# A change to a kernel

A Trainium2 kernel in Tile for eight cores. Each change is traced through the code before it is run; then its result is given, and at the end why.

## The inputs

From the reference program:

~~~python
kernel_name = 'mk_macaron_d1_jaxref_r8_359144'
~~~

The reference program's inputs, by name, type and shape, before any split over the cores:

~~~text
L0_attn_x: bfloat16 [2, 1024, 128]
L0_attn_Wq: bfloat16 [16, 128, 64]
L0_attn_Wk: bfloat16 [16, 128, 64]
L0_attn_Wv: bfloat16 [16, 128, 64]
L0_attn_Wo: bfloat16 [1024, 128]
L0_attn_gamma: bfloat16 [128]
L0_attn_beta: bfloat16 [128]
L0_ffn_shared_w1: bfloat16 [512, 128]
L0_ffn_shared_b1: bfloat16 [512]
L0_ffn_shared_w2: bfloat16 [128, 512]
L0_ffn_shared_b2: bfloat16 [128]
L0_ffn_router_w: bfloat16 [8, 128]
L0_ffn_router_b: bfloat16 [8]
L0_ffn_spec_w1: bfloat16 [8, 512, 128]
L0_ffn_spec_b1: bfloat16 [8, 512]
L0_ffn_spec_w2: bfloat16 [8, 128, 512]
L0_ffn_spec_b2: bfloat16 [8, 128]
~~~

## The kernel

This version passes the check below.

~~~python
from contextlib import ExitStack
from concourse import mybir, bass
F32 = mybir.dt.float32
BF = mybir.dt.bfloat16
U32 = mybir.dt.uint32
AF = mybir.ActivationFunctionType
OP = mybir.AluOpType
ENG = mybir.EngineType
GROUPS = [list(range(8))]
ALL = ("core_a", "core_b", "hbm")
def input_shard_spec():
    return {
        "L0_attn_x": (None, ALL, None),
        "L0_attn_Wq": (ALL, None, None),
        "L0_attn_Wk": (ALL, None, None),
        "L0_attn_Wv": (ALL, None, None),
        "L0_attn_Wo": (ALL, None),
    }
def kernel(tc, ins, outs):
    nc = tc.nc
    PS = bass.MemoryType.PSUM
    with (
        tc.tile_pool(name="const", bufs=1) as cp,
        tc.tile_pool(name="hbuf", bufs=4) as hp,
        tc.tile_pool(name="pbuf", bufs=4) as pp,
        tc.tile_pool(name="ps", bufs=2, space=PS) as ps_s,
        tc.tile_pool(name="pw", bufs=2, space=PS) as ps_w,
        tc.tile_pool(name="po", bufs=2, space=PS) as ps_o,
        tc.manual_schedule(engines={ENG.PE, ENG.Activation, ENG.DVE, ENG.Pool, ENG.SP}),
    ):
        Kernel(nc, tc, ins, outs, cp, hp, pp, ps_s, ps_w, ps_o).run()
class Kernel:
    def __init__(self, nc, tc, ins, outs, cp, hp, pp, ps_s, ps_w, ps_o):
        self.nc, self.tc, self.ins, self.out = nc, tc, ins, outs[0]
        self.cp, self.hp, self.pp, self.ps_s, self.ps_w, self.ps_o = cp, hp, pp, ps_s, ps_w, ps_o
        self.uid = 0
    def T(self, shape, dt, name):
        self.uid += 1
        return self.cp.tile(shape, dt, name=f"{name}_{self.uid}")
    def loads(self):
        nc, ins, T = self.nc, self.ins, self.T
        self.x0 = T([128, 2, 128], BF, "x0")
        nc.scalar.dma_start(out=self.x0[:], in_=ins["L0_attn_x"].rearrange("b p d -> p b d"))
        w1_s, w2_s = ins["L0_ffn_shared_w1"], ins["L0_ffn_shared_w2"]
        w1_e, w2_e = ins["L0_ffn_spec_w1"], ins["L0_ffn_spec_w2"]
        self.w1raw, self.w2 = [None] * 9, [None] * 9
        def tr1(lo, hi):
            t = T([128, (hi - lo) * 512], BF, "w1T")
            src = w1_s[:, :] if lo == 0 else w1_e[lo - 1 : hi - 1].rearrange("e f d -> (e f) d")
            nc.sync.dma_start_transpose(out=t[:], in_=src)
            for e in range(lo, hi):
                self.w1raw[e] = t[:, (e - lo) * 512 : (e - lo + 1) * 512]
        def tr2(lo, hi):
            t = T([128, 4, (hi - lo) * 128], BF, "w2T")
            src = w2_s[:, :] if lo == 0 else w2_e[lo - 1 : hi - 1].rearrange("e d f -> (e d) f")
            nc.sync.dma_start_transpose(out=t[:], in_=src)
            for e in range(lo, hi):
                self.w2[e] = t[:, :, (e - lo) * 128 : (e - lo + 1) * 128]
        self.w1p = T([128, 9, 512], BF, "w1p")
        self.rw = T([8, 128], BF, "rw")
        self.rb = T([8, 1], BF, "rb")
        self.zero = T([128, 512], BF, "zero")
        nc.vector.memset(self.zero[:], 0.0)
        self.b2 = T([128, 128], BF, "b2")
        nc.vector.memset(self.b2[:], 0.0)
        tr1(0, 1)
        nc.scalar.dma_start(out=self.rw[:], in_=ins["L0_ffn_router_w"][:, :])
        nc.scalar.dma_start(out=self.rb[:], in_=ins["L0_ffn_router_b"].rearrange("(e o) -> e o", o=1))
        tr2(0, 1)
        nc.gpsimd.dma_start(out=self.w1p[127:128, 0, :], in_=ins["L0_ffn_shared_b1"].rearrange("(o f) -> o f", o=1))
        nc.gpsimd.dma_start(out=self.w1p[127:128, 1:9, :], in_=ins["L0_ffn_spec_b1"].rearrange("(o e) f -> o e f", o=1))
        nc.gpsimd.dma_start(out=self.b2[0:8, :], in_=ins["L0_ffn_spec_b2"][:, :])
        nc.gpsimd.dma_start(out=self.b2[8:9, :], in_=ins["L0_ffn_shared_b2"].rearrange("(o d) -> o d", o=1))
        for lo, hi in ((1, 3), (3, 6), (6, 9)):
            tr1(lo, hi)
            tr2(lo, hi)
        self.wq, self.wk, self.wv = (T([128, 2, 64], BF, n) for n in ("wq", "wk", "wv"))
        self.wo = T([128, 128], BF, "wo")
        nc.sync.dma_start(out=self.wq[:], in_=ins["L0_attn_Wq"].rearrange("h d e -> d h e"))
        nc.sync.dma_start(out=self.wk[:], in_=ins["L0_attn_Wk"].rearrange("h d e -> d h e"))
        nc.sync.dma_start(out=self.wv[:], in_=ins["L0_attn_Wv"].rearrange("h d e -> d h e"))
        nc.sync.dma_start(out=self.wo[:], in_=ins["L0_attn_Wo"][:, :])
        self.gam, self.bet = T([128, 128], BF, "gam"), T([128, 128], BF, "bet")
        nc.sync.dma_start(out=self.gam[:], in_=ins["L0_attn_gamma"].rearrange("(o d) -> o d", o=1).to_broadcast([128, 128]))
        nc.sync.dma_start(out=self.bet[:], in_=ins["L0_attn_beta"].rearrange("(o d) -> o d", o=1).to_broadcast([128, 128]))
    def consts(self):
        nc, T = self.nc, self.T
        self.ident = T([128, 128], BF, "ident")
        nc.vector.memset(self.ident[:], 0.0)
        self.amat = T([128, 128], BF, "amat")
        nc.vector.memset(self.amat[:], 0.0)
        self.mhalf = T([128, 2], F32, "mhalf")
        nc.vector.memset(self.mhalf[:], -0.5)
        self.vaug = [T([128, 8, 2, 65], BF, f"vaug{b}") for b in range(2)]
        self.xnb = [T([128, 128], BF, f"xnb{b}") for b in range(2)]
        self.combp = [T([128, 128], BF, f"combp{b}") for b in range(2)]
        for b in range(2):
            nc.vector.memset(self.xnb[b][:, 127:128], 1.0)
            nc.vector.memset(self.combp[b][:], 0.0)
            nc.vector.memset(self.combp[b][:, 8:9], 1.0)
        i = self.ident[:]
        a = self.amat[:]
        nc.gpsimd.affine_select(out=a, in_=a, pattern=[[0, 128]], compare_op=OP.not_equal, fill=-1.0, base=-127, channel_multiplier=1)
        nc.gpsimd.affine_select(out=a, in_=a, pattern=[[-1, 128]], compare_op=OP.not_equal, fill=1.0, base=0, channel_multiplier=1)
        nc.gpsimd.affine_select(out=i, in_=i, pattern=[[-1, 128]], compare_op=OP.not_equal, fill=1.0, base=0, channel_multiplier=1)
        self.iota8 = T([128, 2, 2, 8], F32, "iota8")
        nc.gpsimd.iota(self.iota8[:], pattern=[[0, 4], [1, 8]], base=0, channel_multiplier=0, allow_small_or_imprecise_dtypes=True)
        for b in range(2):
            nc.gpsimd.memset(self.vaug[b][:, :, :, 64:65], 1.0)
        warm = T([128, 1], F32, "warm")
        nc.scalar.activation(warm[:], self.mhalf[:, 0:1], AF.Gelu_apprx_tanh)
    def router(self):
        nc, T = self.nc, self.T
        rwf, r127 = T([8, 128], F32, "rwf"), T([8, 1], F32, "r127")
        nc.vector.tensor_copy(r127[:], self.rw[:, 127:128])
        nc.vector.tensor_scalar(rwf[:], self.rw[:], r127[:], None, op0=OP.subtract)
        nc.vector.tensor_copy(rwf[:, 127:128], self.rb[:])
        rhl = T([8, 2, 128], BF, "rhl")
        nc.vector.tensor_copy(rhl[:, 0, :], rwf[:])
        nc.vector.tensor_tensor(rhl[:, 1, :], rwf[:], rhl[:, 0, :], op=OP.subtract)
        self.rhl = rhl
    def router_T(self):
        nc, T, rhl = self.nc, self.T, self.rhl
        prt = self.ps_w.tile([128, 2, 8], BF, name="prt", tag="w")
        for k in range(2):
            nc.tensor.transpose(prt[:, k, :], rhl[:, k, :], self.ident[0:8, 0:8])
        self.rT = T([128, 2, 8], BF, "rT")
        nc.vector.tensor_copy(self.rT[:], prt[:])
        nc.vector.tensor_scalar_mul(self.b2[0:8, :], self.b2[0:8, :], 2.0)
    def rstd(self, srcs, eps):
        nc, T = self.nc, self.T
        n = len(srcs)
        mv = T([128, n, 2], F32, "mv")
        for i, s in enumerate(srcs):
            st = T([128, 6], F32, "st")
            nc.vector.bn_stats(st[:], s)
            nc.vector.bn_aggr(mv[:, i, :], st[:])
        rs = T([128, n], F32, "rs")
        ve = T([128, n], F32, "ve")
        nc.vector.tensor_scalar_add(ve[:], mv[:, :, 1], eps)
        nc.gpsimd.tensor_tensor(rs[:], ve[:], self.mhalf[:, 0:n], op=OP.pow)
        return [(mv[:, i, 0:1], rs[:, i : i + 1]) for i in range(n)]
    def normal(self, out, src, m):
        self.nc.vector.tensor_scalar(out, src, m[0], m[1], op0=OP.subtract, op1=OP.mult)
    def transposed(self, src, out):
        pt = self.ps_w.tile([128, 128], BF, name="pt", tag="w")
        self.nc.tensor.transpose(pt[:], src, self.ident[:])
        self.nc.vector.tensor_copy(out, pt[:])
    def logits(self, xnT, n):
        nc, T = self.nc, self.T
        pl = self.ps_w.tile([128, n, 8], F32, name="pl", tag="w")
        m8, ix = T([128, n, 8], F32, "m8"), T([128, n, 8], U32, "ix")
        for i in range(n):
            for k in range(2):
                nc.tensor.matmul(pl[:, i, :], lhsT=xnT[:, i * 128 : (i + 1) * 128], rhs=self.rT[:, k, :], start=(k == 0), stop=(k == 1))
        lg = T([128, n, 8], F32, "lg")
        nc.vector.tensor_copy(lg[:], pl[:])
        for i in range(n):
            nc.vector.max(m8[:, i, :], lg[:, i, :])
            nc.vector.max_index(ix[:, i, :], m8[:, i, :], lg[:, i, :])
        ixf, df = T([128, n, 2], F32, "ixf"), T([128, n], F32, "df")
        nc.vector.tensor_tensor(df[:], m8[:, :, 0], m8[:, :, 1], op=OP.subtract)
        nc.vector.tensor_copy(ixf[:], ix[:, :, 0:2])
        eq = T([128, n, 2, 8], F32, "eq")
        wide = ixf[:].rearrange("p n (k o) -> p n k o", o=1).to_broadcast([128, n, 2, 8])
        nc.vector.tensor_tensor(eq[:], self.iota8[:, 0:n], wide, op=OP.is_equal)
        return df, eq
    def gate_weights(self, df, eq, n, halves, by_exp):
        nc, T = self.nc, self.T
        th, gw = T([128, n], F32, "th"), T([128, n, 2], F32, "gw")
        if by_exp:
            e1 = T([128, n], F32, "e1")
            nc.scalar.activation(th[:], df[:], AF.Exp, scale=-1.0)
            nc.vector.tensor_scalar(e1[:], th[:], 2.0, 2.0, op0=OP.mult, op1=OP.add)
            nc.vector.reciprocal(gw[:, :, 0], e1[:])
            nc.vector.tensor_tensor(gw[:, :, 1], gw[:, :, 0], th[:], op=OP.mult)
        else:
            nc.scalar.activation(th[:], df[:], AF.Tanh, scale=0.5)
            nc.vector.tensor_scalar(gw[:, :, 0], th[:], 0.25, 0.25, op0=OP.mult, op1=OP.add)
            nc.vector.tensor_scalar(gw[:, :, 1], th[:], -0.25, 0.25, op0=OP.mult, op1=OP.add)
        comb = T([128, n, 8], F32, "comb")
        cTs = {}
        wide = gw[:].rearrange("p n (k o) -> p n k o", o=1).to_broadcast([128, n, 2, 8])
        nc.vector.tensor_tensor(eq[:], eq[:], wide, op=OP.mult)
        nc.vector.tensor_tensor(comb[:], eq[:, :, 0, :], eq[:, :, 1, :], op=OP.add)
        for i, b in enumerate(halves):
            nc.gpsimd.tensor_copy(self.combp[b][:, 0:8], comb[:, i, :])
        return {b: comb[:, i, :] for i, b in enumerate(halves)}
    def gate_transposes(self, halves):
        nc = self.nc
        out = {}
        for b in halves:
            cT = self.T([128, 128], BF, "cT")
            self.transposed(self.combp[b][:], cT[:])
            out[b] = cT
        return out
    def warm(self, n):
        if n:
            pz = self.ps_s.tile([128, 512], F32, name="pz", tag="s")
            for _ in range(n):
                self.nc.tensor.matmul(pz[:], lhsT=self.zero[:, 0:128], rhs=self.zero[:], start=True, stop=True)
    def prep(self, e, on_act):
        nc = self.nc
        pw = self.ps_w.tile([128, 512], F32, name="pw", tag="w")
        nc.tensor.matmul(pw[:], lhsT=self.amat[:], rhs=self.w1raw[e], start=True, stop=True)
        if on_act:
            nc.scalar.copy(self.w1p[0:127, e, :], pw[0:127, :])
        else:
            nc.vector.tensor_copy(self.w1p[0:127, e, :], pw[0:127, :])
    def up(self, es, xnT, n):
        ph = self.ps_s.tile([128, 4 * len(es), n], F32, name="ph", tag="s")
        for k, e in enumerate(es):
            for c in range(4):
                self.nc.tensor.matmul(ph[:, 4 * k + c, :], lhsT=self.w1p[:, e, c * 128 : (c + 1) * 128], rhs=xnT, start=True, stop=True)
        return ph
    def gelu(self, ph, es, n):
        hb = self.hp.tile([128, 4 * len(es), n], BF, name="hb", tag="h")
        self.nc.scalar.activation(hb[:], ph[:], AF.Gelu_apprx_tanh)
        return hb
    def down(self, hb, es, halves, cT, comb, src, acc):
        nc = self.nc
        py = self.ps_o.tile([128, len(es), len(halves), 128], F32, name="py", tag="o")
        for k, e in enumerate(es):
            for i, b in enumerate(halves):
                for c in range(4):
                    nc.tensor.matmul(py[:, k, i, :], lhsT=hb[:, 4 * k + c, i * 128 : (i + 1) * 128], rhs=self.w2[e][:, c, :], start=(c == 0), stop=(c == 3 and e > 0))
                if e == 0:
                    nc.tensor.matmul(py[:, k, i, :], lhsT=cT[b][:], rhs=self.b2[:], start=False, stop=True)
        for k, e in enumerate(es):
            for i, b in enumerate(halves):
                if e == 0:
                    nc.vector.scalar_tensor_tensor(acc[b], py[:, k, i, :], 0.5, src[b], op0=OP.mult, op1=OP.add)
                else:
                    nc.vector.scalar_tensor_tensor(acc[b], py[:, k, i, :], comb[b][:, e - 1 : e], acc[b], op0=OP.mult, op1=OP.add)
    def ffn1(self, open_collective):
        T = self.T
        both = [0, 1]
        src = {b: self.x0[:, b, :] for b in both}
        xnT = T([128, 256], BF, "xnT1")
        self.warm(8)
        self.prep(0, True)
        self.warm(4)
        ms = self.rstd([src[0], src[1]], 1e-5)
        self.prep(1, True)
        self.router()
        for b in both:
            self.normal(self.xnb[b][:, 0:127], src[b][:, 0:127], ms[b])
        self.prep(2, True)
        self.router_T()
        for b in both:
            self.transposed(self.xnb[b][:], xnT[:, b * 128 : (b + 1) * 128])
        h = {}
        up = lambda e: self.up([e], xnT[:], 256)
        p0, p1 = up(0), up(1)
        df, eq = self.logits(xnT[:], 2)
        h[0] = self.gelu(p0, [0], 256)
        comb = self.gate_weights(df, eq, 2, both, False)
        self.cc = open_collective()
        h[1] = self.gelu(p1, [1], 256)
        acc = T([128, 2, 128], F32, "x1")
        self.x1 = {b: acc[:, b, :] for b in both}
        dn = lambda es, hv, hb: self.down(hb, es, hv, cT, comb, src, self.x1)
        self.prep(3, False)
        p2 = up(2)
        h[2] = self.gelu(p2, [2], 256)
        self.prep(4, False)
        cT = self.gate_transposes(both)
        dn([0], both, h[0])
        p = up(3)
        self.prep(5, False)
        dn([1], both, h[1])
        h[3] = self.gelu(p, [3], 256)
        p = up(4)
        dn([2], both, h[2])
        h[4] = self.gelu(p, [4], 256)
        self.prep(6, True)
        p = up(5)
        self.prep(7, False)
        dn([3], both, h[3])
        h[5] = self.gelu(p, [5], 256)
        pa = self.up([6, 7], xnT[:, 0:128], 128)
        self.prep(8, False)
        dn([4], both, h[4])
        ha = self.gelu(pa, [6, 7], 128)
        pb = self.up([8], xnT[:, 0:128], 128)
        hb = self.gelu(pb, [8], 128)
        dn([5], both, h[5])
        pc = self.up([6, 7], xnT[:, 128:256], 128)
        dn([6, 7], [0], ha)
        hc = self.gelu(pc, [6, 7], 128)
        pd = self.up([8], xnT[:, 128:256], 128)
        dn([8], [0], hb)
        hd = self.gelu(pd, [8], 128)
        self.ln2(0)
        dn([6, 7], [1], hc)
        self.ln2_send(0)
        dn([8], [1], hd)
        self.ln2(1)
        self.ln2_send(1)
        for b in both:
            self.x1b[b] = T([128, 128], F32, "x1b")
            self.nc.gpsimd.tensor_tensor(self.x1b[b][:], self.x1[b], self.bet[:], op=OP.add)
    def ln2(self, b):
        (m,) = self.rstd([self.x1[b]], 1e-5)
        self.xn2[b] = self.T([128, 128], BF, "xn2")
        self.normal(self.xn2[b][:], self.x1[b], m)
    def ln2_send(self, b):
        s = self.T([128, 128], BF, "xsend")
        self.transposed(self.xn2[b][:], s[:])
        n = self.cc.remote_dma_broadcast_einops(self.xa[b][:], s[:], remote_sem=self.cc.sems[b], repeat="R p f -> S p R f")
        self.cc.wait_inc(self.cc.sems[b], n, acquire=[self.xa[b][:]])
    def qkv(self, b, half, what, on_act=False):
        nc = self.nc
        xT = self.xa[b][:].rearrange("p r t -> p (r t)")
        sl = slice(half * 512, (half + 1) * 512)
        copy = nc.scalar.copy if on_act else nc.vector.tensor_copy
        if what in "qk":
            w, dst = (self.wq, self.qT[b]) if what == "q" else (self.wk, self.kT[b])
            pq = self.ps_w.tile([128, 512], F32, name="pq", tag="w")
            nc.tensor.matmul(pq[:], lhsT=w[:].rearrange("p h e -> p (h e)"), rhs=xT[:, sl], start=True, stop=True)
            copy(dst[:, sl], pq[:])
        else:
            pv = self.ps_w.tile([128, 4, 128], F32, name="pv", tag="w")
            for i in range(4):
                t0 = half * 4 + i
                nc.tensor.matmul(pv[:, i, :], lhsT=xT[:, t0 * 128 : (t0 + 1) * 128], rhs=self.wv[:].rearrange("p h e -> p (h e)"), start=True, stop=True)
            copy(self.vaug[b][:, half * 4 : half * 4 + 4, :, 0:64], pv[:].rearrange("p i (h e) -> p i h e", h=2))
    def scores(self, b, u):
        j, t0, t1 = u
        nc = self.nc
        js = slice(j * 128, (j + 1) * 128)
        s = self.ps_s.tile([128, 2, 512], F32, name="s", tag="s")
        for i in range(t0, t1):
            for h in range(2):
                hs = slice(h * 64, (h + 1) * 64)
                k = i - t0
                nc.tensor.matmul(s[:, h, k * 128 : (k + 1) * 128], lhsT=self.kT[b][hs, i * 128 : (i + 1) * 128], rhs=self.qT[b][hs, js], start=True, stop=True)
        return s
    def probs(self, u, s):
        j, t0, t1 = u
        nc, n = self.nc, t1 - t0
        p = self.pp.tile([128, 2, n * 128], BF, name="p", tag="P")
        nc.scalar.activation(p[:], s[:, :, 0 : n * 128], AF.Exp, scale=0.125)
        if t1 == j + 1:
            d = p[:, :, (n - 1) * 128 : n * 128]
            nc.gpsimd.affine_select(out=d, in_=d, pattern=[[0, 2], [1, 128]], compare_op=OP.is_ge, fill=0.0, base=0, channel_multiplier=-1)
        return p
    def av(self, b, u, p):
        j, t0, t1 = u
        nc = self.nc
        if j % 2 == 0 and t0 == 0:
            self.o = self.ps_o.tile([128, 2, 2, 65], F32, name="o", tag="o")
        for h in range(2):
            for i in range(t0, t1):
                k = i - t0
                nc.tensor.matmul(self.o[:, j % 2, h, :], lhsT=p[:, h, k * 128 : (k + 1) * 128], rhs=self.vaug[b][:, i, h, :], start=(j % 2 == 0 and h == 0 and i == 0), stop=(j % 2 == 1 and h == 1 and i == j))
    def norm(self, b, m):
        nc, o = self.nc, self.o
        rz = self.T([128, 2, 2], F32, "rz")
        nc.vector.reciprocal(rz[:], o[:, :, :, 64])
        ob = self.T([128, 2, 2, 64], BF, "ob")
        nc.vector.tensor_tensor(ob[:], o[:, :, :, 0:64], rz[:].rearrange("p a (h o) -> p a h o", o=1).to_broadcast([128, 2, 2, 64]), op=OP.mult)
        return ob
    def turn(self, ob):
        nc = self.nc
        pt = self.ps_w.tile([128, 2, 128], BF, name="pto", tag="w")
        for k in range(2):
            nc.tensor.transpose(pt[:, k, :], ob[:, k].rearrange("p h e -> p (h e)"), self.ident[:])
        oT = self.T([128, 2, 128], BF, "oT")
        nc.vector.tensor_copy(oT[:], pt[:])
        return oT
    def project(self, b, m, oT):
        nc = self.nc
        py = self.ps_w.tile([128, 2, 128], F32, name="pyo", tag="w")
        for k in range(2):
            nc.tensor.matmul(py[:, k, :], lhsT=oT[:, k, :], rhs=self.wo[:], start=True, stop=True)
        nc.vector.tensor_copy(self.ysend[b][:, 2 * m : 2 * m + 2, :], py[:])
    def send_y(self, b):
        n = self.cc.remote_dma_broadcast_einops(self.yr[b][:], self.ysend[b][:], remote_sem=self.cc.sems[2 + b], rearrange="R P S F -> S P R F")
        self.cc.wait_inc(self.cc.sems[2 + b], n, acquire=[self.yr[b][:]])
    def attention(self, b, fillers):
        units = []
        for j in range(8):
            units += [(j, 0, j + 1)] if j < 4 else [(j, 0, 4), (j, 4, j + 1)]
        n = len(units)
        S = {0: self.scores(b, units[0])}
        P = {}
        later = []
        for i in range(n + 1):
            if i < n:
                P[i] = self.probs(units[i], S[i])
            if i + 1 < n:
                S[i + 1] = self.scores(b, units[i + 1])
            for due in [x for x in later if x[0] <= i]:
                due[1]()
                later.remove(due)
            for f in fillers.get(i, []):
                f()
            if i >= 1:
                u = units[i - 1]
                self.av(b, u, P[i - 1])
                if u[0] % 2 == 1 and u[2] == u[0] + 1:
                    self.after_pair(b, u[0] // 2, i, later)
        return later
    def after_pair(self, b, m, i, later):
        ob = self.norm(b, m)
        cell = {}
        def one():
            cell["oT"] = self.turn(ob)
        def two():
            self.project(b, m, cell["oT"])
        later += [(i + 1, one), (i + 2, two)]
    def ysum(self, b):
        nc = self.nc
        py = self.ps_w.tile([128, 128], F32, name="pys", tag="w")
        for r in range(8):
            nc.tensor.matmul(py[:], lhsT=self.ident[:], rhs=self.yr[b][:, r, :], start=(r == 0), stop=(r == 7))
        y = self.T([128, 128], F32, "y")
        nc.vector.tensor_tensor(y[:], py[:], self.xn2[b][:], op=OP.add)
        return y
    def ln3(self, b, y):
        nc, T = self.nc, self.T
        (m,) = self.rstd([y[:]], 1e-3)
        yn = T([128, 128], F32, "yn")
        nc.vector.scalar_tensor_tensor(yn[:], y[:], m[0], self.gam[:], op0=OP.subtract, op1=OP.mult)
        self.x2[b] = T([128, 128], F32, "x2")
        nc.vector.scalar_tensor_tensor(self.x2[b][:], yn[:], m[1], self.x1b[b][:], op0=OP.mult, op1=OP.add)
    def ln4(self, b):
        (m,) = self.rstd([self.x2[b][:]], 1e-5)
        self.normal(self.xnb[b][:, 0:127], self.x2[b][:, 0:127], m)
    def ln4_T(self, b):
        self.xnT2[b] = self.T([128, 128], BF, "xnT2")
        self.transposed(self.xnb[b][:], self.xnT2[b][:])
    def finish(self, b):
        nc = self.nc
        osend = self.T([128, 128], BF, "osend")
        nc.vector.tensor_copy(osend[:], self.x3[b])
        n = self.cc.remote_dma_broadcast_einops(self.orec[b][:], osend[:], remote_sem=self.cc.sems[4 + b], repeat="R p f -> S p R f")
        self.cc.wait_inc(self.cc.sems[4 + b], n, acquire=[self.orec[b][:]])
        nc.sync.dma_start(out=self.out[b].rearrange("(r p) d -> p r d", p=128), in_=self.orec[b][:])
    EXPERTS = ([0, 1], [2, 3], [4, 5], [6, 7], [8])
    def run(self):
        T, tc = self.T, self.tc
        two = lambda shape, dt, name: [T(shape, dt, name + str(b)) for b in range(2)]
        self.xn2, self.x1b, self.x2, self.xnT2, self.x3 = ({} for _ in range(5))
        self.xa, self.yr, self.orec, self.ysend = (two([128, 8, 128], BF, n) for n in ("xa", "yr", "orec", "ysend"))
        self.qT, self.kT = two([128, 1024], BF, "qT"), two([128, 1024], BF, "kT")
        self.loads()
        self.consts()
        shared = [t[:] for t in self.xa + self.yr + self.orec]
        with ExitStack() as stack:
            self.ffn1(lambda: stack.enter_context(tc.collective(replica_groups=GROUPS, shared_outs=shared, sems=6)))
            for w, act in (("q", True), ("k", False), ("v", False)):
                self.qkv(0, 0, w, act)
            Q = lambda b, half, w: (lambda: self.qkv(b, half, w))
            later = self.attention(0, {0: [Q(0, 1, "q")], 1: [Q(0, 1, "k")], 2: [Q(0, 1, "v")], 6: [Q(1, 0, "q")], 8: [Q(1, 0, "k")], 10: [Q(1, 0, "v")]})
            st = {}
            def y0():
                st["y"] = self.ysum(0)
            def l3():
                self.ln3(0, st["y"])
            def lg():
                st["de"] = self.logits(self.xnT2[0][:], 1)
            def gw():
                st["comb"] = self.gate_weights(*st["de"], 1, [0], True)
            def gT():
                st["cT"] = self.gate_transposes([0])
            ends = [f for _, f in later]
            later = self.attention(
                1,
                {
                    0: [ends[0], Q(1, 1, "q")],
                    1: [ends[1], lambda: self.send_y(0), Q(1, 1, "k")],
                    2: [Q(1, 1, "v")],
                    5: [y0, l3],
                    6: [lambda: self.ln4(0)],
                    7: [lambda: self.ln4_T(0)],
                    8: [lg],
                    9: [gw],
                    11: [gT],
                },
            )
            comb, cT = st["comb"], st["cT"]
            es = self.EXPERTS
            xs = {0: self.x2[0][:]}
            self.x3[0] = T([128, 128], F32, "x3")[:]
            up = lambda b, k: self.up(es[k], self.xnT2[b][:], 128)
            ph = {0: up(0, 0)}
            later[0][1]()
            ph[1] = up(0, 1)
            later[1][1]()
            self.send_y(1)
            hb = {}
            for k in range(5):
                hb[k] = self.gelu(ph[k], es[k], 128)
                if k >= 1:
                    if k + 1 < 5:
                        ph[k + 1] = up(0, k + 1)
                    self.down(hb[k - 1], es[k - 1], [0], cT, comb, xs, self.x3)
            y1 = self.ysum(1)
            self.down(hb[4], es[4], [0], cT, comb, xs, self.x3)
            self.warm(8)
            self.ln3(1, y1)
            self.ln4(1)
            self.finish(0)
            self.ln4_T(1)
            xs[1] = self.x2[1][:]
            self.x3[1] = T([128, 128], F32, "x3")[:]
            ph = {0: up(1, 0)}
            df, eq = self.logits(self.xnT2[1][:], 1)
            ph[1] = up(1, 1)
            hb = {0: self.gelu(ph[0], es[0], 128)}
            comb = self.gate_weights(df, eq, 1, [1], False)
            cT = self.gate_transposes([1])
            for k in range(1, 5):
                hb[k] = self.gelu(ph[k], es[k], 128)
                if k + 1 < 5:
                    ph[k + 1] = up(1, k + 1)
                self.down(hb[k - 1], es[k - 1], [1], cT, comb, xs, self.x3)
            self.down(hb[4], es[4], [1], cT, comb, xs, self.x3)
            self.finish(1)
~~~

## The check

Each version is built for the chip and then run in the instruction-level simulator with its race detector on. The run must end, and the outputs must be finite and agree with the reference within bounds. A version can fail by a data race, a semaphore race, a deadlock, NaN or inf, wrong values, a read of memory that it has not written, or a refusal by the build. The simulator fills memory that was never written with NaN and refuses most reads of bytes that still belong to an earlier tile. Tile gives a tile its slot at its first write; tiles of one tag take their slots in the order in which the code first writes them, while other ready work may be reordered; a deadlock over slots is found when the kernel is built.

## Change 1, to the kernel above

~~~diff
--- before.py
+++ after.py
@@ -21,7 +21,7 @@
     PS = bass.MemoryType.PSUM
     with (
         tc.tile_pool(name="const", bufs=1) as cp,
-        tc.tile_pool(name="hbuf", bufs=4) as hp,
+        tc.tile_pool(name="hbuf", bufs=7) as hp,
         tc.tile_pool(name="pbuf", bufs=4) as pp,
         tc.tile_pool(name="ps", bufs=2, space=PS) as ps_s,
         tc.tile_pool(name="pw", bufs=2, space=PS) as ps_w,
@@ -66,14 +66,15 @@
         tr1(0, 1)
         nc.scalar.dma_start(out=self.rw[:], in_=ins["L0_ffn_router_w"][:, :])
         nc.scalar.dma_start(out=self.rb[:], in_=ins["L0_ffn_router_b"].rearrange("(e o) -> e o", o=1))
-        tr2(0, 1)
         nc.gpsimd.dma_start(out=self.w1p[127:128, 0, :], in_=ins["L0_ffn_shared_b1"].rearrange("(o f) -> o f", o=1))
         nc.gpsimd.dma_start(out=self.w1p[127:128, 1:9, :], in_=ins["L0_ffn_spec_b1"].rearrange("(o e) f -> o e f", o=1))
         nc.gpsimd.dma_start(out=self.b2[0:8, :], in_=ins["L0_ffn_spec_b2"][:, :])
         nc.gpsimd.dma_start(out=self.b2[8:9, :], in_=ins["L0_ffn_shared_b2"].rearrange("(o d) -> o d", o=1))
-        for lo, hi in ((1, 3), (3, 6), (6, 9)):
-            tr1(lo, hi)
-            tr2(lo, hi)
+        tr1(1, 5)
+        tr1(5, 9)
+        tr2(0, 1)
+        tr2(1, 5)
+        tr2(5, 9)
         self.wq, self.wk, self.wv = (T([128, 2, 64], BF, n) for n in ("wq", "wk", "wv"))
         self.wo = T([128, 128], BF, "wo")
         nc.sync.dma_start(out=self.wq[:], in_=ins["L0_attn_Wq"].rearrange("h d e -> d h e"))
@@ -233,73 +234,76 @@
                 else:
                     nc.vector.scalar_tensor_tensor(acc[b], py[:, k, i, :], comb[b][:, e - 1 : e], acc[b], op0=OP.mult, op1=OP.add)
     def ffn1(self, open_collective):
-        T = self.T
-        both = [0, 1]
-        src = {b: self.x0[:, b, :] for b in both}
-        xnT = T([128, 256], BF, "xnT1")
+        T, es = self.T, self.EXPERTS
+        src = {b: self.x0[:, b, :] for b in range(2)}
+        xnT = [T([128, 128], BF, "xnT1") for _ in range(2)]
+        up = lambda b, k: self.up(es[k], xnT[b][:], 128)
         self.warm(8)
         self.prep(0, True)
-        self.warm(4)
-        ms = self.rstd([src[0], src[1]], 1e-5)
-        self.prep(1, True)
-        self.router()
-        for b in both:
-            self.normal(self.xnb[b][:, 0:127], src[b][:, 0:127], ms[b])
-        self.prep(2, True)
+        self.warm(2)
+        for b in range(2):
+            (m,) = self.rstd([src[b]], 1e-5)
+            if b == 0:
+                self.router()
+            self.normal(self.xnb[b][:, 0:127], src[b][:, 0:127], m)
+            if b == 0:
+                self.transposed(self.xnb[b][:], xnT[b][:])
+                self.prep(1, True)
+        ph = {0: up(0, 0)}
+        self.prep(2, False)
+        self.prep(3, True)
+        h = {(0, 0): self.gelu(ph[0], es[0], 128)}
+        self.transposed(self.xnb[1][:], xnT[1][:])
+        ph[1] = up(0, 1)
         self.router_T()
-        for b in both:
-            self.transposed(self.xnb[b][:], xnT[:, b * 128 : (b + 1) * 128])
-        h = {}
-        up = lambda e: self.up([e], xnT[:], 256)
-        p0, p1 = up(0), up(1)
-        df, eq = self.logits(xnT[:], 2)
-        h[0] = self.gelu(p0, [0], 256)
-        comb = self.gate_weights(df, eq, 2, both, False)
+        self.prep(4, False)
+        self.prep(5, True)
+        h[0, 1] = self.gelu(ph[1], es[1], 128)
+        de = self.logits(xnT[0][:], 1)
+        ph[2] = up(0, 2)
+        self.prep(6, False)
+        self.prep(7, True)
+        h[0, 2] = self.gelu(ph[2], es[2], 128)
+        comb = self.gate_weights(*de, 1, [0], False)
+        ph[3] = up(0, 3)
+        self.prep(8, False)
+        h[0, 3] = self.gelu(ph[3], es[3], 128)
+        cT = self.gate_transposes([0])
+        de = self.logits(xnT[1][:], 1)
+        ph[4] = up(0, 4)
+        h[0, 4] = self.gelu(ph[4], es[4], 128)
+        comb.update(self.gate_weights(*de, 1, [1], False))
         self.cc = open_collective()
-        h[1] = self.gelu(p1, [1], 256)
         acc = T([128, 2, 128], F32, "x1")
-        self.x1 = {b: acc[:, b, :] for b in both}
-        dn = lambda es, hv, hb: self.down(hb, es, hv, cT, comb, src, self.x1)
-        self.prep(3, False)
-        p2 = up(2)
-        h[2] = self.gelu(p2, [2], 256)
-        self.prep(4, False)
-        cT = self.gate_transposes(both)
-        dn([0], both, h[0])
-        p = up(3)
-        self.prep(5, False)
-        dn([1], both, h[1])
-        h[3] = self.gelu(p, [3], 256)
-        p = up(4)
-        dn([2], both, h[2])
-        h[4] = self.gelu(p, [4], 256)
-        self.prep(6, True)
-        p = up(5)
-        self.prep(7, False)
-        dn([3], both, h[3])
-        h[5] = self.gelu(p, [5], 256)
-        pa = self.up([6, 7], xnT[:, 0:128], 128)
-        self.prep(8, False)
-        dn([4], both, h[4])
-        ha = self.gelu(pa, [6, 7], 128)
-        pb = self.up([8], xnT[:, 0:128], 128)
-        hb = self.gelu(pb, [8], 128)
-        dn([5], both, h[5])
-        pc = self.up([6, 7], xnT[:, 128:256], 128)
-        dn([6, 7], [0], ha)
-        hc = self.gelu(pc, [6, 7], 128)
-        pd = self.up([8], xnT[:, 128:256], 128)
-        dn([8], [0], hb)
-        hd = self.gelu(pd, [8], 128)
+        self.x1 = {b: acc[:, b, :] for b in range(2)}
+        dn = lambda b, k: self.down(h[b, k], es[k], [b], cT, comb, src, self.x1)
+        for k in range(5):
+            p = up(1, k)
+            if k == 1:
+                cT.update(self.gate_transposes([1]))
+            dn(0, k)
+            h[1, k] = self.gelu(p, es[k], 128)
         self.ln2(0)
-        dn([6, 7], [1], hc)
+        self.fold()
+        dn(1, 0)
+        dn(1, 1)
         self.ln2_send(0)
-        dn([8], [1], hd)
+        for k in (2, 3, 4):
+            dn(1, k)
         self.ln2(1)
-        self.ln2_send(1)
-        for b in both:
-            self.x1b[b] = T([128, 128], F32, "x1b")
-            self.nc.gpsimd.tensor_tensor(self.x1b[b][:], self.x1[b], self.bet[:], op=OP.add)
+    def fold(self):
+        nc = self.nc
+        wT = []
+        for w in (self.wq, self.wk):
+            t = self.T([128, 128], BF, "wT")
+            self.transposed(w[:].rearrange("p h e -> p (h e)"), t[:])
+            wT.append(t)
+        pm = self.ps_w.tile([128, 2, 128], F32, name="pm", tag="w")
+        for h in range(2):
+            hs = slice(h * 64, (h + 1) * 64)
+            nc.tensor.matmul(pm[:, h, :], lhsT=wT[0][hs, :], rhs=wT[1][hs, :], start=True, stop=True)
+        self.wm = self.T([128, 2, 128], BF, "wm")
+        nc.vector.tensor_copy(self.wm[:], pm[:])
     def ln2(self, b):
         (m,) = self.rstd([self.x1[b]], 1e-5)
         self.xn2[b] = self.T([128, 128], BF, "xn2")
@@ -314,11 +318,10 @@
         xT = self.xa[b][:].rearrange("p r t -> p (r t)")
         sl = slice(half * 512, (half + 1) * 512)
         copy = nc.scalar.copy if on_act else nc.vector.tensor_copy
-        if what in "qk":
-            w, dst = (self.wq, self.qT[b]) if what == "q" else (self.wk, self.kT[b])
-            pq = self.ps_w.tile([128, 512], F32, name="pq", tag="w")
-            nc.tensor.matmul(pq[:], lhsT=w[:].rearrange("p h e -> p (h e)"), rhs=xT[:, sl], start=True, stop=True)
-            copy(dst[:, sl], pq[:])
+        if what != "v":
+            pq = self.ps_w.tile([128, 4, 128], F32, name="pq", tag="w")
+            nc.tensor.matmul(pq[:], lhsT=self.wm[:, what, :], rhs=xT[:, sl], start=True, stop=True)
+            copy(self.qm[b][:, half * 4 : half * 4 + 4, what, :], pq[:])
         else:
             pv = self.ps_w.tile([128, 4, 128], F32, name="pv", tag="w")
             for i in range(4):
@@ -328,21 +331,17 @@
     def scores(self, b, u):
         j, t0, t1 = u
         nc = self.nc
-        js = slice(j * 128, (j + 1) * 128)
-        s = self.ps_s.tile([128, 2, 512], F32, name="s", tag="s")
+        s = self.ps_s.tile([128, 4, 256], F32, name="s", tag="s")
         for i in range(t0, t1):
-            for h in range(2):
-                hs = slice(h * 64, (h + 1) * 64)
-                k = i - t0
-                nc.tensor.matmul(s[:, h, k * 128 : (k + 1) * 128], lhsT=self.kT[b][hs, i * 128 : (i + 1) * 128], rhs=self.qT[b][hs, js], start=True, stop=True)
+            nc.tensor.matmul(s[:, i - t0, :], lhsT=self.xa[b][:, i, :], rhs=self.qm[b][:, j].rearrange("p h s -> p (h s)"), start=True, stop=True)
         return s
     def probs(self, u, s):
         j, t0, t1 = u
         nc, n = self.nc, t1 - t0
-        p = self.pp.tile([128, 2, n * 128], BF, name="p", tag="P")
-        nc.scalar.activation(p[:], s[:, :, 0 : n * 128], AF.Exp, scale=0.125)
+        p = self.pp.tile([128, n, 2, 128], BF, name="p", tag="P")
+        nc.scalar.activation(p[:].rearrange("p n h s -> p n (h s)"), s[:, 0:n, :], AF.Exp, scale=0.125)
         if t1 == j + 1:
-            d = p[:, :, (n - 1) * 128 : n * 128]
+            d = p[:, n - 1]
             nc.gpsimd.affine_select(out=d, in_=d, pattern=[[0, 2], [1, 128]], compare_op=OP.is_ge, fill=0.0, base=0, channel_multiplier=-1)
         return p
     def av(self, b, u, p):
@@ -350,10 +349,9 @@
         nc = self.nc
         if j % 2 == 0 and t0 == 0:
             self.o = self.ps_o.tile([128, 2, 2, 65], F32, name="o", tag="o")
-        for h in range(2):
-            for i in range(t0, t1):
-                k = i - t0
-                nc.tensor.matmul(self.o[:, j % 2, h, :], lhsT=p[:, h, k * 128 : (k + 1) * 128], rhs=self.vaug[b][:, i, h, :], start=(j % 2 == 0 and h == 0 and i == 0), stop=(j % 2 == 1 and h == 1 and i == j))
+        for i in range(t0, t1):
+            for h in range(2):
+                nc.tensor.matmul(self.o[:, j % 2, h, :], lhsT=p[:, i - t0, h, :], rhs=self.vaug[b][:, i, h, :], start=(j % 2 == 0 and h == 0 and i == 0), stop=(j % 2 == 1 and h == 1 and i == j))
     def norm(self, b, m):
         nc, o = self.nc, self.o
         rz = self.T([128, 2, 2], F32, "rz")
@@ -378,15 +376,15 @@
     def send_y(self, b):
         n = self.cc.remote_dma_broadcast_einops(self.yr[b][:], self.ysend[b][:], remote_sem=self.cc.sems[2 + b], rearrange="R P S F -> S P R F")
         self.cc.wait_inc(self.cc.sems[2 + b], n, acquire=[self.yr[b][:]])
-    def attention(self, b, fillers):
+    def attention(self, b, order, fillers):
         units = []
-        for j in range(8):
+        for j in order:
             units += [(j, 0, j + 1)] if j < 4 else [(j, 0, 4), (j, 4, j + 1)]
         n = len(units)
         S = {0: self.scores(b, units[0])}
         P = {}
         later = []
-        for i in range(n + 1):
+        for i in range(n + 2):
             if i < n:
                 P[i] = self.probs(units[i], S[i])
             if i + 1 < n:
@@ -396,9 +394,9 @@
                 later.remove(due)
             for f in fillers.get(i, []):
                 f()
-            if i >= 1:
-                u = units[i - 1]
-                self.av(b, u, P[i - 1])
+            if i >= 2:
+                u = units[i - 2]
+                self.av(b, u, P[i - 2])
                 if u[0] % 2 == 1 and u[2] == u[0] + 1:
                     self.after_pair(b, u[0] // 2, i, later)
         return later
@@ -444,16 +442,21 @@
         two = lambda shape, dt, name: [T(shape, dt, name + str(b)) for b in range(2)]
         self.xn2, self.x1b, self.x2, self.xnT2, self.x3 = ({} for _ in range(5))
         self.xa, self.yr, self.orec, self.ysend = (two([128, 8, 128], BF, n) for n in ("xa", "yr", "orec", "ysend"))
-        self.qT, self.kT = two([128, 1024], BF, "qT"), two([128, 1024], BF, "kT")
+        self.qm = two([128, 8, 2, 128], BF, "qm")
         self.loads()
         self.consts()
         shared = [t[:] for t in self.xa + self.yr + self.orec]
         with ExitStack() as stack:
             self.ffn1(lambda: stack.enter_context(tc.collective(replica_groups=GROUPS, shared_outs=shared, sems=6)))
-            for w, act in (("q", True), ("k", False), ("v", False)):
+            for w, act in ((0, True), (1, False), ("v", False)):
                 self.qkv(0, 0, w, act)
             Q = lambda b, half, w: (lambda: self.qkv(b, half, w))
-            later = self.attention(0, {0: [Q(0, 1, "q")], 1: [Q(0, 1, "k")], 2: [Q(0, 1, "v")], 6: [Q(1, 0, "q")], 8: [Q(1, 0, "k")], 10: [Q(1, 0, "v")]})
+            def l2():
+                self.ln2_send(1)
+                for b in range(2):
+                    self.x1b[b] = T([128, 128], F32, "x1b")
+                    self.nc.gpsimd.tensor_tensor(self.x1b[b][:], self.x1[b], self.bet[:], op=OP.add)
+            later = self.attention(0, range(8), {0: [l2, Q(0, 1, 0)], 1: [Q(0, 1, 1)], 2: [Q(0, 1, "v")], 7: [Q(1, 0, 0)], 8: [Q(1, 0, 1)], 10: [Q(1, 0, "v")]})
             st = {}
             def y0():
                 st["y"] = self.ysum(0)
@@ -468,9 +471,10 @@
             ends = [f for _, f in later]
             later = self.attention(
                 1,
+                (2, 3, 4, 5, 6, 7, 0, 1),
                 {
-                    0: [ends[0], Q(1, 1, "q")],
-                    1: [ends[1], lambda: self.send_y(0), Q(1, 1, "k")],
+                    0: [ends[0], Q(1, 1, 0)],
+                    1: [ends[1], lambda: self.send_y(0), Q(1, 1, 1)],
                     2: [Q(1, 1, "v")],
                     5: [y0, l3],
                     6: [lambda: self.ln4(0)],
~~~

### Trace

1. The diff, in order.
 - `hbuf` goes from 4 to 7 slots, tag "h".
 - The expert weight transposes become `tr1(1, 5)`, `tr1(5, 9)`, `tr2(0, 1)`, `tr2(1, 5)`, `tr2(5, 9)` on SP.
 - `ffn1` works one half at a time through the five expert groups; tags "s", "w", "o", "h".
 - `fold` is new: it transposes `wq` and `wk`, writes `pm` (tag "w", [128,2,128] F32) and copies it to `wm`.
 - `qkv` writes `qm[b][:, half*4:half*4+4, what, :]` in place of `qT`/`kT`.
 - `scores` contracts `xa` with `qm`; `s` is [128,4,256] F32.
 - `probs` and `av` take the layout [128,n,2,128].
 - `attention` gains `order`, runs `range(n + 2)`, and delays `av` by two units.
 - `run` allocates `qm`, moves the second send into `l2`, and gives half 1 the order (2,3,4,5,6,7,0,1).

2. PSUM space. `s` is 4·256·4 = 4096 B, two banks, and so is `ph` at [128,8,128]. Two slots of "s" take 4 banks, "w" takes 2 and "o" takes 2: 8 of 8, the same total as before.

3. Slots of "h". Do seven cover the longest hold? `h[0,0]` to `h[0,4]` take five; `h[1,0]` and `h[1,1]` take the sixth and seventh. `h[1,2]` needs the slot of `h[0,0]`, whose reader `dn(0, 0)` was issued at k=0. `h[1,4]` follows `dn(0, 2)` in the same way. No cycle arises.

4. Transposed weights. `tr1(1, 5)` fills t [128, 2048] from 4·512 rows, and `w1raw[e]` takes 512-column slices from (e-1)·512. `tr2(1, 5)` fills [128,4,512]. All transposes are on SP, a single transpose stream. Readers in `prep` and `down` come later in code, so the dependencies are recorded.

5. Gate data in `ffn1`. `dn(0, 0)` reads `cT[0]` and `dn(1, 0)` reads `cT[1]`. The second is added at k=1 of the first loop, before `dn(1, 0)`. `comb.update(...)` precedes the loop, and `iota8[:, 0:1]` matches n=1. This closes.

6. `fold` algebra. After the transpose, `wT` has (h e) on partitions, so `pm[:, h]` = Wq_h Wk_h^T with rows indexing the query dimension. `wm.T @ xT` puts the key dimension on partitions, and `lhsT=self.xa[b][:, i, :]` contracts it. The scores have keys on partitions, as the causal `affine_select` expects.

7. `fold` banks. h=0 uses partitions 0–63 and h=1 uses 64–127, so these are different row tiles, while `pm` is 1024 B in one bank. Can they collide? The Trainium skill's PSUM page says different row tiles may not access one bank at the same time and that software must keep them apart. Nothing but PE queue order stands between these two matmuls. This is a real hazard on the chip; whether the race detector counts a PE–PE pair is not in the printed lines. It stays open as a possible bank conflict.

8. `av` accumulation. At the even j, i=0, h=0 has `start` true, clearing the bank's bits. h=1 and the odd j then write their columns for the first time with clear bits and overwrite. Later i accumulate. Swapping the loops keeps the start matmul first, so the sums are right.

9. P slots and the loop tail. With a delay of two, P[i], P[i-1] and P[i-2] are live: three of four slots. n is 12, so i runs 0 to 13. The last pair's `av` is at i=13, leaving entries due at 14 and 15: exactly `later[0]` and `later[1]`. In half 1, pair 3 ends at unit 9, i=11, with its entries due at 12 and 13, both run inside the loop.

10. Half 0 of `qm`. Units 0–3 are j=0..3, and j=4 is unit 4, scored at i=3. `Q(0, 1, 0)` runs at i=0 and `Q(0, 1, 1)` at i=1, both before it. `vaug` half 1 is written at i=2, before `av` of unit 5 at i=7. This closes.

11. Half 1 of `qm`. Is every column written before `scores` reads it? Under the order (2,3,4,...), the units are 0:(2,0,3), 1:(3,0,4), 2:(4,0,4), 3:(4,4,5). Each trip runs `P[i]`, then `S[i + 1] = self.scores(b, units[i + 1])`, then the due entries, then the fillers.
 - Before the loop: unit 0 reads `qm[1][:, 2]`, written by `Q(1, 0, 0)` and `Q(1, 0, 1)` at i=7 and 8 of the earlier call.
 - i=0: unit 1 reads `qm[1][:, 3]`, also written. Fillers run `Q(1, 1, 0)`, which writes `qm[1][:, 4:8, 0, :]`.
 - i=1: `scores(1, (4,0,4))` reads `qm[1][:, 4]` for both heads as 256 columns. Only afterwards do the fillers run `Q(1, 1, 1)`, which writes `qm[1][:, 4:8, 1, :]`.
 So head 1 of j=4 is read before its only writer is issued.

12. Could another line supply those bytes? `qm` is written only in `qkv`; half 1 with `what` 1 of b=1 appears only in that filler. No memset covers it. A Tile dependency follows code order, so the later write is made to wait for the read. Under the old order j=4 was unit 4, scored at i=3, where the same filler position was early enough.

13. Weighing. The unwritten read of `qm[1][:, 4, 1, :]` is certain on every schedule: four matmuls of 128 unwritten columns, NaN in the simulator. The row-tile bank sharing in `fold` comes earlier in time but depends on detection. The forecast is a failure by a read of unwritten memory, with a PSUM conflict as the alternative.

Verdict before the run: it reads memory that it has not written, or goes out of bounds (chance of passing: 3 in 100).

### Result

The version failed with a data race.

~~~text
concourse.bass_interp.WorkerRaceCondition: Worker process crashed during simulation: 1 (exit code 1), 2 (exit code 1), 3 (exit code 1), 4 (exit code 1), 5 (exit code 1), 6 (exit code 1), 7 (exit code 1), 8 (exit code 1)
Worker 1 raised bass_rust.PsumBankConflict: PSUM bank conflict (core 0): PE WRITE(pm_506) and the earlier PE WRITE(pm_506) both use PSUM bank 5, partitions 0-31, and nothing orders them: the earlier instruction is PE instruction #282 and engine PE is only synchronized with PE instructions through #280. PSUM collision: two Tensor Engine matmuls from different row tiles (stationary operands at SBUF partitions 0 and 64, tiling mode 64x128) write the same PSUM bank quadrant (partitions 0-127 and 0-127) without ordering. The PE array runs different row tiles of one tiling mode concurrently; on trn2 [cut]
Prior Instruction I-507 :  PE Matmult wait:S[DVE_88]>=69 out=[dt.float32@pm_506_set:[[256, 128], [1, 128]]] in=[dt.bfloat16@wT_81_502_set:[[128, 64], [1, 128]], dt.bfloat16@wT_80_498_set:[[128, 64], [1, 128]]] start_tensor_calc=True stop_tensor_calc=True tile_size=(64, 128) tile_position=(0, 0) ldweights=False  layer=timed_kernel
Current Instruction I-508 :  PE Matmult out=[dt.float32@pm_506_set+128:[[256, 128], [1, 128]]] in=[dt.bfloat16@wT_81_502_set+8192:[[128, 64], [1, 128]], dt.bfloat16@wT_80_498_set+8192:[[128, 64], [1, 128]]] start_tensor_calc=True stop_tensor_calc=True tile_size=(64, 128) tile_position=(64, 0) ldweights=False  update:S[PE_88]+=2 layer=timed_kernel
Prior Instruction Traceback:
File "kernel.py", line 31, in kernel
Kernel(nc, tc, ins, outs, cp, hp, pp, ps_s, ps_w, ps_o).run()
File "kernel.py", line 450, in run
self.ffn1(lambda: stack.enter_context(tc.collective(replica_groups=GROUPS, shared_outs=shared, sems=6)))
File "kernel.py", line 287, in ffn1
~~~

## Trying a fix

Step 7 found this fault: `fold`'s two matmuls, from row tiles 0 and 64, put both heads of `pm_506` in PSUM bank 5, with nothing but queue order between them. Separate `pm` tiles supply separate banks. Step 11's hidden fault is mended too: `Q(1, 1, 1)` moves to trip 0, before `scores` of j=4.

~~~diff
--- before.py
+++ after.py
@@ -299,10 +299,10 @@
             self.transposed(w[:].rearrange("p h e -> p (h e)"), t[:])
             wT.append(t)
-        pm = self.ps_w.tile([128, 2, 128], F32, name="pm", tag="w")
+        self.wm = self.T([128, 2, 128], BF, "wm")
         for h in range(2):
+            pm = self.ps_w.tile([128, 128], F32, name="pm", tag="w")
             hs = slice(h * 64, (h + 1) * 64)
-            nc.tensor.matmul(pm[:, h, :], lhsT=wT[0][hs, :], rhs=wT[1][hs, :], start=True, stop=True)
-        self.wm = self.T([128, 2, 128], BF, "wm")
-        nc.vector.tensor_copy(self.wm[:], pm[:])
+            nc.tensor.matmul(pm[:], lhsT=wT[0][hs, :], rhs=wT[1][hs, :], start=True, stop=True)
+            nc.vector.tensor_copy(self.wm[:, h, :], pm[:])
     def ln2(self, b):
         (m,) = self.rstd([self.x1[b]], 1e-5)
@@ -474,6 +474,6 @@
                 (2, 3, 4, 5, 6, 7, 0, 1),
                 {
-                    0: [ends[0], Q(1, 1, 0)],
-                    1: [ends[1], lambda: self.send_y(0), Q(1, 1, 1)],
+                    0: [ends[0], Q(1, 1, 0), Q(1, 1, 1)],
+                    1: [ends[1], lambda: self.send_y(0)],
                     2: [Q(1, 1, "v")],
                     5: [y0, l3],
~~~

Each head gets its own bank from the two slots of tag "w", and each `pm` is copied before its slot is reused, so the PSUM total stays 8 banks. Both heads of `qm[1]` for j=4 to 7 are written before trip 1 reads them. The extra "w" tile holds no slot across trips. The remaining risk is a later fault not yet reached, or rounding from the bf16 `wm`; both look small. Chance of passing: 87 in 100.

The patched version passed the check.

The patched version was not run on a chip. The patch cures both faults and keeps `fold`, the two-head `scores` and the new order. It gives up the single copy of `pm` to `wm` and the later trip for `Q(1, 1, 1)`. No run tested either hunk alone, so neither is proven by itself.

## Why change 1 failed

The rule that decides the case is in the Trainium skill's PSUM page: matmuls from different row tiles of one tiling mode may not write one PSUM bank quadrant unless something orders them, and disjoint columns do not separate them. Before the change, the 64-row matmuls of `scores` were protected by the width of `s`, [128, 2, 512] F32, which gave each head its own bank.

The second fault has its own rule: a tile must be written, in code order, before the line that reads it, because Tile makes a later write wait for the earlier read and does not move it forward.

A chip would be harmed too by the first fault: the skill page reports that two such TensorE writes, measured, raise error 1004 at four or more fp32 columns per matmul; here there are 128.

The trace in hindsight. The forecast was wrong in its ranking. Step 7 had the lines, the row tiles and the bank, but left the conflict "open" because "whether the race detector counts a PE–PE pair is not in the printed lines", and step 13 put it second. The check's own list includes races, and the skill page that the step cites states the hazard for exactly a PE–PE pair. `fold` also runs inside `ffn1`, before any `scores` of half 1, so it is met first. The comparison with the old `scores`, which had two 64-row tiles in separate banks, was never made.

Steps 11 and 12 found a second fault by correct tracing, and step 10 rightly cleared half 0. The first run stopped before that fault, and the patched version mends it together with the bank conflict, so no run shows it; it rests on the trace.

Step 9's "both run inside the loop" for entries due at 12 and 13 holds.

To carry over. When a change adds matmuls of one tiling mode whose operands start at different partition offsets, such as 0 and 64, check that their outputs share no PSUM bank quadrant or that something stronger than PE queue order separates them; disjoint columns of one bank are not enough.
